# A change to a kernel

A Trainium2 kernel in raw Bass. Each change is traced through the code before it is run; then its result is given, and at the end why.

## The inputs

From the reference program:

~~~python
kernel_name = 'mk_early_fusion_d1_tok_img1024_r4_fcc297'
~~~

The reference program's inputs, by name, type and shape:

~~~text
x: float32 [32, 96, 96, 3]
txt: float32 [32, 77, 256]
L0_tok_W: float32 [256, 768]
L0_tok_b: float32 [256]
L0_attn_Wq: float32 [256, 256]
L0_attn_Wk: float32 [256, 256]
L0_attn_Wv: float32 [256, 256]
L0_attn_Wo: float32 [256, 256]
L0_ffn_phi_w: float32 [2048, 256]
L0_ffn_phi_b: float32 [2048]
L0_ffn_expert_w: float32 [64, 256, 256]
L0_ffn_expert_b: float32 [64, 256]
~~~

## The kernel

This version passes the check below. Parts that the changes do not touch are left out, as marked.

~~~python
import numpy as np
import concourse.bass as bass
from concourse import mybir
from contextlib import ExitStack
F32 = mybir.dt.float32
F32R = mybir.dt.float32r
ALU = mybir.AluOpType
ACT = mybir.ActivationFunctionType
AX_X = mybir.AxisListType.X
BATCH, PATCHES, WORDS, C = 32, 36, 77, 256
T = PATCHES + WORDS
TOKENS = BATCH * T
PDIM = 16 * 16 * 3
KP = PDIM // 128
KC = C // 128
HEADS, DH = 16, 16
EXPERTS, SLOTS = 64, 32
E = EXPERTS * SLOTS
EB = E // 128
EPB = 128 // SLOTS
# ... lines 21 to 24 left out
FULL_TILES = TOKENS // 128
SHORT = TOKENS - FULL_TILES * 128
TILES = FULL_TILES + 1
COMBINE_RING = 4
TG = 4
class Count:
    def __init__(self, k, per, rest):
        self.k, self.per, self.rest = k, per, rest
# ... lines 33 to 40 left out
def val(n):
    return n if isinstance(n, int) else n.k * n.per + n.rest
def head_of(g, j):
    return 8 * (g // 2) + 2 * j + g % 2
def embed(nc, ctx, lasting, patches, wt, bias_row, emb, loads, identity, ident):
    tiles = BATCH * PATCHES // 128
    BANKS = 4
    turn = {-4: range(0, 1), -3: range(1, 3), -2: range(3, 6), -1: range(6, tiles), 0: range(0)}
    sb = lambda name, shape, dt=F32: ctx.enter_context(nc.sbuf_tensor(f"embed_{name}", shape, dt, side="right"))
    sem = lambda name: lasting.enter_context(nc.semaphore(f"embed_{name}"))
# ... lines 51 to 61 left out
    ident_in = sem("ident_in")
# ... lines 63 to 65 left out
    emb_out = [sem("emb_out0"), sem("emb_out1"), sem("emb_out2")]
    def sync(sp, b):
        if b == -4:
            for i in range(2):
                part = slice(i * KP // 2, (i + 1) * KP // 2)
# ... lines 71 to 135 left out
def attend(nc, ctx, lasting, embedded, emb_out, begun, ident_in, first_tile, emb, txt, rope_cos, rope_sin, identity, ident, wqk, wv, wo, phi, slot_bias, phi_parts, h2):
# ... lines 137 to 139 left out
    sb = lambda name, shape, dt=F32: ctx.enter_context(nc.sbuf_tensor(f"attend_{name}", shape, dt))
    pb = lambda name, shape: ctx.enter_context(nc.psum_tensor(f"attend_{name}", shape, F32))
    sem = lambda name: lasting.enter_context(nc.semaphore(f"attend_{name}"))
# ... lines 143 to 147 left out
    stats, mv, rstd = sb("stats", [T, 6]), sb("mv", [T, 2]), sb("rstd", [T, 1])
    power, eps = sb("power", [T, 1]), sb("eps", [T, 1])
    xn = [sb(f"xn{i}", [T, C]) for i in range(2)]
    xt_hi = [sb(f"xt_hi{i}", [128, KC, T], F32R) for i in range(2)]
    xt_lo = [sb(f"xt_lo{i}", [128, KC, T], F32R) for i in range(2)]
# ... lines 153 to 165 left out
    phi_raw, phi_drop = sb("phi_raw", [128, KC, E]), sb("phi_drop", [128, E])
    PIECES = 4
# ... lines 168 to 178 left out
    HALF = GROUPS // 2
    tables_in = sem("tables_in")
    phi_in, phi_sub_ok, phi_hi_ok, phi_lo_ok = sem("phi_in"), sem("phi_sub_ok"), sem("phi_hi_ok"), sem("phi_lo_ok")
    h_ld = [sem("h_ld0"), sem("h_ld1")]
    hr_ld = [sem("hr_ld0"), sem("hr_ld1")]
    h2_out = [sem("h2_out0"), sem("h2_out1")]
    consts, values_clear, pads_ok, stack_clear = sem("consts"), sem("values_clear"), sem("pads_ok"), sem("stack_clear")
    stats_ok, mv_ok, xn_ok = sem("stats_ok"), sem("mv_ok"), sem("xn_ok")
    var_ok, rstd_ok = sem("var_ok"), sem("rstd_ok")
    xt_ps_ok, xt_hi_ok, xt_lo_ok = sem("xt_ps_ok"), sem("xt_hi_ok"), sem("xt_lo_ok")
# ... lines 189 to 191 left out
    score_ok, max_ok, qmax_ps_ok, qmax_ok = sem("score_ok"), sem("max_ok"), sem("qmax_ps_ok"), sem("qmax_ok")
# ... lines 193 to 195 left out
    wo_ok, h2_ok = sem("wo_ok"), sem("h2_ok")
# ... lines 197 to 199 left out
    def steps(eng, step, enter, follow, last=BATCH + 2):
        def straight(b):
            step(b, lambda n: (b + n) // 2, b % 2, [0 <= b + n < BATCH for n in (3, 2, 1, 0, -1, -2)])
        for b in range(-3, 5):
            if b <= 0:
                enter(eng, b)
            straight(b)
        with eng.Fori(0, (BATCH - 8) // 2) as k:
            for c in (5, 6):
                step(Count(k, 2, c), lambda n, c=c: Count(k, 1, (c + n) // 2), c % 2, [True] * 6)
        for b in range(BATCH - 3, last):
            straight(b)
            follow(eng, b)
    def sync(sp, follow):
# ... lines 214 to 217 left out
        def step(b, half, par, flags):
            normalises, projects, turns, scores, finishes, adds = flags
            if normalises and (not isinstance(b, int) or b + 5 < BATCH):
                sp.wait_ge(xn_ok, val(b + 4))
                load(h_in, h_ld, b + 5, 1 - par)
            if adds:
                sp.wait_ge(h2_ok, val(b - 1))
                sp.dma_start(h2[bass.ds(val((b - 2) * T), T), :], h_out[par][:]).then_inc(h2_out[par], 16)
            if scores:
                load(h_res, hr_ld, b, par)
# ... lines 228 to 249 left out
    def vector(dve, follow, rest):
# ... lines 251 to 266 left out
        def add(b, half, par, turns):
            dve.wait_ge(wo_ok, val(b - 1))
            dve.wait_ge(v_ok, val(b + 2) if turns else BATCH)
            dve.wait_ge(hr_ld[par], val(32 * (half(-2) + 1)))
            if not isinstance(b, int) or b >= 4:
                dve.wait_ge(h2_out[par], val(16 * half(-2)))
            nc.vector.tensor_tensor(h_out[par][:], wo_ps, h_res[par][:], ALU.add).then_inc(h2_ok, 1)
        def low(b, normalises):
            dve.wait_ge(ont_hi_ok, val(b))
            dve.wait_ge(xt_hi_ok, val(b + 4) if normalises else BATCH)
            nc.vector.tensor_tensor(ont_lo[:], ont_ps, ont_hi[:].bitcast(F32), ALU.subtract).then_inc(ont_lo_ok, 1)
        def step(b, half, par, flags):
# ... lines 279 to 299 left out
            if projects:
# ... lines 301 to 306 left out
                for e in range(2):
                    last = nc.vector.tensor_tensor(
# ... lines 309 to 325 left out
    def gpsimd(pool, follow):
# ... lines 327 to 333 left out
        def step(b, half, par, flags):
            normalises, projects, turns, scores, finishes, adds = flags
            if normalises:
                pool.wait_ge(mv_ok, val(b + 4))
                nc.gpsimd.tensor_tensor(mv[:, 1:2], mv[:, 1:2], eps[:], ALU.add).then_inc(var_ok, 1)
                pool.wait_ge(var_ok, val(b + 4))
                nc.gpsimd.tensor_tensor(rstd[:], mv[:, 1:2], power[:], ALU.pow).then_inc(rstd_ok, 1)
            if projects:
                pool.wait_ge(rope_ok, val(b + 3))
                if scores:
                    pool.wait_ge(qmax_ps_ok, val(b + 1))
                by_parity = lambda t, s: t[:, HEADS * s:HEADS * (s + 1)].rearrange("p (a j e) d -> p a j e d", j=GH, e=2)
                for s in range(2):
                    for e in range(2):
                        dst = stack[par][:, s].rearrange("p (a e j) r -> p a e j r", e=2, j=GH)[:, :, e, :, 0:DH]
                        nc.gpsimd.tensor_tensor(dst, by_parity(rope_a, s)[:, :, :, e], by_parity(rope_b, s)[:, :, :, e],
                                                ALU.add).then_inc(stack_ok, 1)
            if isinstance(b, int) and 0 <= b < PIECES:
                pool.wait_ge(phi_in, 80)
                i = b
                rows = slice(0, 128 if i < PIECES // KC else 127)
                part = slice(i * KC * E // PIECES % E, i * KC * E // PIECES % E + KC * E // PIECES)
                nc.gpsimd.tensor_tensor(piece(phi_raw, i)[rows], piece(phi_raw, i)[rows], phi_drop[rows, part],
                                        ALU.subtract).then_inc(phi_sub_ok, 1)
            if isinstance(b, int) and 1 <= b <= PIECES:
                i = b - 1
                pool.wait_ge(phi_hi_ok, i + 1)
                nc.gpsimd.tensor_tensor(piece(phi_lo, i), piece(phi_raw, i), piece(phi_hi, i).bitcast(F32),
                                        ALU.subtract).then_inc(phi_lo_ok, 1)
        e_gpsimd(pool, -4)
        steps(pool, step, e_gpsimd, follow)
    def scalar(act, follow, rest):
# ... lines 366 to 372 left out
        def exp_half(b, i):
            act.wait_ge(shifted_ok, val(b + 1))
            wait_for(act, pv_ok, b)
            part = slice(HALF * i, HALF * (i + 1))
# ... lines 377 to 387 left out
        def step(b, half, par, flags):
# ... lines 389 to 426 left out
    def tensor(pe, follow, ahead, rest):
# ... lines 428 to 475 left out
        def step(b, half, par, flags):
# ... lines 477 to 517 left out
            if normalises:
                pe.wait_ge(xn_ok, val(b + 4))
                wait_for(pe, h2_ok, b - 1)
                wait_for(pe, v_ok, b + 2)
                for k in range(KC):
                    last = nc.tensor.transpose(xt_ps[:, k, :], xn[1 - par][:, 128 * k:128 * k + 128], ident[0:T, 0:T])
                last.then_inc(xt_ps_ok, 1)
            if scores:
                if turns:
                    pe.wait_ge(k_ok, val(b + 2))
                pe.wait_ge(v_ok, val(b + 1))
                for g in range(GROUPS):
                    pe.wait_ge(exp_ok, val(2 * b + g // HALF + 1))
                    last = weigh_values(par, g)
                last.then_inc(pv_ok, 1)
# ... lines 533 to 540 stand in the diff
    sb = lambda name, shape, dt=F32: ctx.enter_context(nc.sbuf_tensor(f"slots_{name}", shape, dt))
    pb = lambda name, shape: ctx.enter_context(nc.psum_tensor(f"slots_{name}", shape, F32))
    sem = lambda name: ctx.enter_context(nc.semaphore(f"slots_{name}"))
    RING = 2 * TG
    NB = 4
    XB = EXPERTS // NB
    UNITS = EB // 2
    PER = UNITS // TG
    CT_STORES = 2 * EPB
    LAST = TILES - 1
    bank = lambda c: slice(c * XB, (c + 1) * XB)
    shalf = lambda i: slice(i * SLOTS // 2, (i + 1) * SLOTS // 2)
    nhalf = lambda i: slice(i * EXPERTS // 2, (i + 1) * EXPERTS // 2)
# ... lines 554 to 558 left out
    behind = [sb(f"disp{i}", [128, EXPERTS, SLOTS]) for i in range(TG + 1, RING)]
    with ExitStack() as first:
        group = [first.enter_context(nc.sbuf_tensor(f"slots_disp{i}", [128, EXPERTS, SLOTS], F32)) for i in range(TG, 0, -1)]
    hi, lo = [[sb(f"{part}{i}", [128, EB, 128], F32R) for i in range(2)] for part in ("hi", "lo")]
    ct = [sb(f"ct{i}", [128, EB, 128]) for i in range(2)]
    disp = [sb("disp0", [128, EXPERTS, SLOTS]), *group[::-1], *behind]
    h_t = [sb(f"h_t{i}", [128, C]) for i in range(2)]
    xn = [sb(f"xn{i}", [128, C + 1]) for i in range(2)]
    x = [sb(f"x{i}", [128, C]) for i in range(RING)]
# ... lines 568 to 573 stand in the diff
    e_stats, e_mv, e_rstd = sb("e_stats", [128, EB, 6]), sb("e_mv", [128, EB, 2]), sb("e_rstd", [128, EB])
    e_power = sb("e_power", [128, EB])
    part_sum = [sb(f"part_sum{i}", [128, 2, C]) for i in range(2)]
    logits = pb("logits", [128, EXPERTS, SLOTS])
    p_turn = [pb(f"p_turn{i}", [128, 4, 128]) for i in range(2)]
    p_sum = [pb(f"p_sum{i}", [128, 2, C]) for i in range(2)]
    w = w_slots + [disp[i][:].rearrange("p n s -> p (n s)").rearrange("p (j k c) -> p j k c", j=EPB, k=KC)
                   for i in (5, 6, 7, 0)]
    WRING = len(w)
    xst = [t[:, 0:C].rearrange("p (k c) -> p k c", k=KC) for t in xn]
    y = [t[:] for t in h_t]
    flat = logits[:].rearrange("p n s -> p (n s)")
    p_t = [flat[:, 512 * i:512 * i + 256].rearrange("p (k c) -> p k c", k=KC) for i in range(2)]
    p_y = [flat[:, 512 * (2 + i):512 * (2 + i) + C] for i in range(2)]
    as_weights = lambda t: t.rearrange("p (b c) -> p b c", c=128)
    raw = ([as_weights(comb[i][:].rearrange("p s n -> p (s n)")) for i in (1, 0)] + [ct[i][:] for i in (1, 0)])
# ... lines 590 to 595 stand in the diff
    xt_ps_ok, xt_hi_ok, xt_lo_ok = sem("xt_ps_ok"), sem("xt_hi_ok"), sem("xt_lo_ok")
    logit_ok, dmax_ok, dsub_ok, cmax_ok, csub_ok = sem("logit_ok"), sem("dmax_ok"), sem("dsub_ok"), sem("cmax_ok"), sem("csub_ok")
    dexp_ok, cexp_ok, dsum_ok, csum_ok = sem("dexp_ok"), sem("cexp_ok"), sem("dsum_ok"), sem("csum_ok")
    drec_ok, crec_ok, disp_ok, comb_ok = sem("drec_ok"), sem("crec_ok"), sem("disp_ok"), sem("comb_ok")
    kept_ok, copied_ok = sem("kept_ok"), sem("copied_ok")
    ct_ps_ok, ct_ok, sum_ok, acc_ok = sem("ct_ps_ok"), sem("ct_ok"), sem("sum_ok"), sem("acc_ok")
# ... lines 602 to 607 left out
    hi_ok, lo_ok, mm_ok, half_ok, o_ok = sem("hi_ok"), sem("lo_ok"), sem("mm_ok"), sem("half_ok"), sem("o_ok")
    st = [sem("st0"), sem("st1")]
    static = lambda t: isinstance(t, int)
    rows_of = lambda t: SHORT if static(t) and t == 0 else 128
    first_row = lambda t: 0 if static(t) and t == 0 else t * 128 - (128 - SHORT)
# ... lines 613 to 620 stand in the diff
                step(Count(k, RING, c), lambda n, c=c: Count(k, TG, (c + n) // 2), c)
        for t in range(LAST - RING + 1, LAST + 1):
            step(t, lambda n: (t + n) // 2, t)
    def lead(eng, b, start, begin):
        if b == start:
            eng.wait_ge(phi_lo_ok, pieces)
            begin()
    def turns(eng, step):
# ... lines 629 to 642 left out
    def own_sums(t):
        return static(t) and t == LAST
    def summed_before(t, c):
        return 2 * t - 2 - 2 * ((c - 1) % TG)
    FINAL = PER * LAST
    def sync(sp, attend):
        def load(t, par):
            sp.dma_start(h_t[par][0:rows_of(t)], h2[bass.ds(val(first_row(t)), rows_of(t)), :]).then_inc(h_ld[par], 16)
        def begin():
# ... lines 652 to 657 stand in the diff
            sp.wait_ge(ct_ok, val(4 * (t + 1)))
            to = ct_dram[bass.ds(val(t * 128), 128), :, 0:rows].rearrange("(j b h) i w -> h j i b w", j=EPB, h=2)
            for h in range(2):
                for j in range(EPB):
                    start = 64 * h + j
                    sp.dma_start(to[h, j], ct[par][start:start + 4 * EB - 3:4, :, 0:rows]).then_inc(ct_st[par], 16)
        def load_expert(i):
            if i >= WRING:
                sp.wait_ge(y_ps_ok, i - WRING + 1)
            sp.dma_start(w[i % WRING], wexp[i]).then_inc(w_in[i % WRING], 16)
        def load_weights(n, c, rows):
            t = 0 if static(n) and n == FULL_TILES else n + 1
            sp.dma_start(raw[c][:, :, 0:rows], ct_dram[bass.ds(val(t * 128), 128), :, 0:rows]).then_inc(w_ld[c], 16)
# ... lines 671 to 673 left out
        def step(t, half, c):
            if static(t) and t < -1:
                return
            if not static(t) or t + 3 < TILES:
                sp.wait_ge(x_ok, val(t + 2))
                load(t + 3, (c + 3) % 2)
            if static(t) and t == LAST:
                sp.wait_ge(logit_ok, NB * TILES)
                for i in range(2 * KC):
                    load_expert(i)
                sp.wait_ge(sum_ok, FINAL)
                for i in range(2 * KC, WRING):
                    load_expert(i)
            if not static(t) or t >= 1:
                store(t - 1, (c + 1) % 2)
# ... lines 689 to 719 left out
    def vector(dve, attend):
# ... lines 721 to 726 left out
        def norm(n, par, rows, half):
            dve.wait_ge(h_ld[par], val(16 * (half + 1)))
            nc.vector.bn_stats(stats[0:rows], h_t[par][0:rows]).then_inc(stats_ok, 1)
            dve.drain()
            nc.vector.bn_aggr(mv[0:rows], stats[0:rows]).then_inc(mv_ok, 1)
        def norm_end(n, par, rows):
            dve.wait_ge(rstd_ok, val(n + 1))
            wait_for(dve, kept_ok, n - 1)
            wait_for(dve, xt_ps_ok, n - 1)
            nc.vector.tensor_scalar(xn[par][0:rows, 0:C], h_t[par][0:rows], mv[0:rows, 0:1], rstd[0:rows],
                                    ALU.subtract, ALU.mult).then_inc(x_ok, 1)
        def keep_sum(s, u):
            part = xacc[:, 2 * u:2 * u + 2, :]
# ... lines 740 to 742 left out
            nc.vector.tensor_tensor(part, p_sum[u % 2][:], part, ALU.add).then_inc(acc_ok, 1)
        def combine_sum(n, par, rows):
            dve.wait_ge(cexp_ok, val(2 * (n + 1)))
            wait_for(dve, comb_ok, n)
            nc.vector.reduce_sum(csum[0:rows, 0], comb[par % 2][0:rows], AX_X).then_inc(csum_ok, 1)
            dve.wait_ge(csum_ok, val(n + 1))
            nc.vector.reciprocal(csum[0:rows, 1], csum[0:rows, 0]).then_inc(crec_ok, 1)
        def dispatch_in(t, c, rows, b):
            dve.wait_ge(logit_ok, val(NB * t + b + 1))
            nc.vector.reduce_max(dmax[0:rows, bank(b)], logits[0:rows, bank(b), :], AX_X).then_inc(dmax_ok, 1)
            dve.wait_ge(dmax_ok, val(NB * t + b + 1))
            if b == 0 and (not static(t) or t >= RING):
                dve.wait_ge(sum_ok, val(summed_before(t, c)))
# ... lines 756 to 765 stand in the diff
            nc.vector.reduce_max(cmax[0:rows], comb[c % 2][0:rows], AX_X).then_inc(cmax_ok, 1)
        def dispatch_sum(t, c, rows):
            dve.wait_ge(dexp_ok, val(2 * (t + 1)))
            wait_for(dve, disp_ok, t)
# ... lines 770 to 783 stand in the diff
                norm(t + 2, c % 2, rows_of(t + 2), half(2))
            if static(t) and t == LAST:
                dve.wait_ge(disp_ok, LAST)
                for i in range(2):
                    dve.wait_ge(dexp_ok, 2 * LAST + i + 1)
                    nc.vector.reduce_sum(dsum[:, 0, nhalf(i)], disp[c % RING][:, nhalf(i), :], AX_X).then_inc(dsum_ok, 1)
                    dve.wait_ge(dsum_ok, LAST + i + 1)
                    nc.vector.reciprocal(dsum[:, 1, nhalf(i)], dsum[:, 0, nhalf(i)]).then_inc(drec_ok, 1)
                keep_sum(*sums(t, c)[0])
            combine_max(t, c, rows)
            if ahead:
                norm_end(t + 2, c % 2, rows_of(t + 2))
            if static(t) and t == LAST:
                keep_sum(*sums(t, c)[1])
                return
            dispatch_sum(t, c, rows)
            for s, u in sums(t, c) if own_sums(t) else []:
                keep_sum(s, u)
# ... lines 802 to 830 stand in the diff
            part = xacc[:, 2 * u:2 * u + 2, :]
            dve.wait_ge(sum_ok, FINAL + u + 1)
            dve.wait_ge(add_ok, min(FINAL - UNITS + u + 1, FINAL - 2))
            nc.vector.tensor_tensor(part, p_sum[u % 2][:], part, ALU.add).then_inc(last_ok, 1)
            dve.wait_ge(last_ok, u + 1)
            nc.vector.tensor_scalar(part, part, CLIP_LO, CLIP_HI, ALU.max, ALU.min).then_inc(clip_ok, 1)
# ... lines 837 to 885 left out
    def gpsimd(pool, attend):
# ... lines 887 to 889 left out
        def add_sum(s, u):
            pool.wait_ge(acc_ok, val(s + 1))
            pool.wait_ge(add_ok, val(s - UNITS + 1))
            part = xacc[:, 2 * u:2 * u + 2, :]
            nc.gpsimd.tensor_tensor(part, part, part_sum[u % 2][:], ALU.add).then_inc(add_ok, 1)
        def step(t, half, c):
            live, nxt, ahead = flags(t)
# ... lines 897 to 907 stand in the diff
            if last:
                for i in range(2):
                    pool.wait_ge(drec_ok, LAST + i + 1)
# ... lines 911 to 917 stand in the diff
                    nc.gpsimd.tensor_tensor(m, m, cmax[0:rows, shalf(i)].unsqueeze(2).broadcast_to([rows, SLOTS // 2, EXPERTS]),
                                            ALU.subtract).then_inc(csub_ok, 1)
                if not last:
                    pool.wait_ge(drec_ok, val(t + 1))
                    d = disp[c % RING][0:rows]
                    nc.gpsimd.tensor_tensor(d, d, dsum[0:rows, 1].unsqueeze(2).broadcast_to([rows, EXPERTS, SLOTS]),
                                            ALU.mult).then_inc(disp_ok, 1)
                if units:
                    add_sum(*units[1])
                pool.wait_ge(crec_ok, val(t + 1))
                m = comb[c % 2][0:rows]
                nc.gpsimd.tensor_tensor(m, m, csum[0:rows, 1].unsqueeze(2).broadcast_to([rows, SLOTS, EXPERTS]),
                                        ALU.mult).then_inc(comb_ok, 1)
# ... lines 931 to 937 left out
        def deviation(u):
            part = slice(2 * u, 2 * u + 2)
# ... lines 940 to 943 left out
        def low_part(i):
            pool.wait_ge(y_hi_ok, i + 1)
            nc.gpsimd.tensor_tensor(y_lo[:, i], y[i % 2], y_hi[:, i].bitcast(F32), ALU.subtract).then_inc(y_lo_ok, 1)
# ... lines 947 to 953 left out
        def send(n, turn, c, rows):
            t = 0 if static(n) and n == FULL_TILES else n + 1
            pool.wait_ge(o_ok, val(n + 1))
            pool.dma_start(out[bass.ds(val(first_row(t)), rows), :], o[c % 2][0:rows]).then_inc(st[c % 2], 16)
        turns(pool, send)
# ... lines 959 to 965 stand in the diff
            nc.scalar.activation(ct[par][:, 4 * q:4 * q + 4, 0:rows_of(t)], p_turn[q % 2][:, :, 0:rows_of(t)],
                                 ACT.Copy).then_inc(ct_ok, 1)
        def keep_sum(s, u):
            act.wait_ge(sum_ok, val(s + 1))
            if static(s) and s < UNITS:
                if s == 0:
                    for i in range(2):
                        act.wait_ge(h2_out[i], 16 * (BATCH // 2))
                nc.scalar.activation(xacc[:, 2 * u:2 * u + 2, :], p_sum[u % 2][:], ACT.Copy).then_inc(acc_ok, 1)
                return
            act.wait_ge(add_ok, val(s - 1))
            nc.scalar.activation(part_sum[u % 2][:], p_sum[u % 2][:], ACT.Copy).then_inc(acc_ok, 1)
        def step(t, half, c):
            live, nxt, ahead = flags(t)
            rows, nrows = rows_of(t), rows_of(t + 1)
# ... lines 981 to 983 left out
            def exp_half(buf, cut, before, per, done, i):
                act.wait_ge(before, val(2 * per * t + per * (i + 1)))
                part = buf[0:rows, cut(i), :]
# ... lines 987 to 1012 left out
            if weights:
                keep_quarter(t - 1, (c + 1) % 2, half(-1), 0)
                keep_quarter(t - 1, (c + 1) % 2, half(-1), 1)
                if units and not filling:
                    keep_sum(*units[1])
            for i in range(2):
                if live and not filling:
                    exp_half(comb[c % 2], shalf, csub_ok, 1, cexp_ok, i)
                if weights:
                    keep_quarter(t - 1, (c + 1) % 2, half(-1), 2 + i)
# ... lines 1023 to 1050 stand in the diff
            act.wait_ge(norm_ok, 2 * u + 2)
            part = xacc[:, 2 * u:2 * u + 2, :]
            nc.scalar.activation(part, part, ACT.Tanh).then_inc(tanh_ok, 1)
        def keep_turned(i):
            act.wait_ge(t_ps_ok, i + 1)
            wait_for(act, y_ps_ok, i - 1)
            nc.scalar.activation(xst[i % 2], p_t[i % 2], ACT.Copy).then_inc(t_ok, 1)
        def high_part(i):
            act.wait_ge(y_ok, i + 1)
            nc.scalar.activation(y_hi[:, i], y[i % 2], ACT.Copy).then_inc(y_hi_ok, 1)
# ... lines 1061 to 1090 left out
    def tensor(pe, attend):
        def turn_x(t, c, nrows):
            pe.wait_ge(x_ok, val(t + 2))
            if static(t) and t == -1:
                pe.wait_ge(qmax_ok, BATCH)
            wait_for(pe, ct_ok, 4 * (t - 2) + 3)
            for k in range(KC):
# ... lines 1098 to 1109 stand in the diff
                last = nc.tensor.transpose(p_turn[q % 2][:, i, 0:rows], weights[:, 128 * e:128 * e + 128],
                                           ident[0:rows, 0:rows])
            last.then_inc(ct_ps_ok, 1)
        def add_products(u, tiles, newest):
            for i in range(2):
                e = 2 * u + i
# ... lines 1116 to 1124 stand in the diff
                group = (c - 1) // TG
                tiles = [(0, SHORT)] if c <= TG else [(d % RING, 128) for d in range(TG * group - TG + 1, TG * group + 1)]
                done = t - (c - 1) % TG
                if u == 0 and c > TG:
                    pe.wait_ge(disp_ok, val(done - 1))
                pe.wait_ge(kept_ok, val(done))
# ... lines 1131 to 1139 stand in the diff
                for i, (a, wt) in enumerate(((xt_hi, phi_hi), (xt_hi, phi_lo), (xt_lo, phi_hi))):
                    for k in range(KC):
                        last = nc.tensor.matmul(out_b, a[:, k, 0:nrows], wt[:, k, cols], start=i == 0 and k == 0,
                                                stop=i == 2 and k == KC - 1)
                last.then_inc(logit_ok, 1)
        def step(t, half, c):
            live, nxt, ahead = flags(t)
            nrows = rows_of(t + 1)
            if nxt:
                turn_x(t, c, nrows)
            early = static(t) and t <= TG
            if nxt and early:
                multiply_logits(t, nrows, range(NB))
            multiply_group(t, c)
            woven = nxt and not early
            if not static(t) or t >= 1:
                turn_weights(t - 1, c + 1, 0)
                turn_weights(t - 1, c + 1, 1)
                for q in (2, 3):
                    if woven:
                        multiply_logits(t, nrows, [q - 2])
# ... lines 1161 to 1178 stand in the diff
            pe.wait_ge(disp_ok, TILES - 1)
            pe.wait_ge(kept_ok, TILES)
            if u < 2:
                pe.wait_ge(acc_ok, FINAL + u - 1)
            else:
                pe.wait_ge(last_ok, u - 1)
            add_products(u, last_group, TILES + (u >= UNITS // 2)).then_inc(sum_ok, 1)
        def turn(i):
            pe.wait_ge(tanh_ok, i // 2 + 1)
            if i < 2:
                pe.wait_ge(copied_ok, NB * TILES)
# ... lines 1190 to 1241 left out
def program(nc, patches, txt, wt, tok_b, wqk, wv, wo, phi, phi_b, wexp, ebias, rope_cos, rope_sin, identity, out):
    emb = nc.dram_tensor("emb", (BATCH * PATCHES, C), F32, kind="Internal").ap()
    h2 = nc.dram_tensor("h2", (TOKENS, C), F32, kind="Internal").ap()
    ct = nc.dram_tensor("combine_t", (TILES * 128, EB, 128), F32, kind="Internal").ap()
    def parts(ctx, name, shape):
        return [ctx.enter_context(nc.sbuf_tensor(f"{name}_{part}", shape, F32R)) for part in ("hi", "lo")]
    with (nc.sbuf_tensor("ident", [128, 128], F32) as ident, ExitStack() as whole):
        with ExitStack() as shared:
            phi_parts = parts(shared, "phi", [128, KC, E])
        w_slots = [whole.enter_context(nc.sbuf_tensor(f"expert_w{i}", [128, EPB, KC, C], F32))[:] for i in range(2 * KC)]
        with ExitStack() as first:
            wqk_parts = parts(first, "wqk", [128, KC, 2 * C])
            wv_parts = parts(first, "wv", [128, KC, C])
# ... lines 1255 to 1264 stand in the diff
            @block.sync
            def _(sp):
                s_sync(sp, a_sync)
            @block.vector
            def _(dve):
                s_vector(dve, a_vector)
            @block.gpsimd
# ... lines 1272 to 1279 left out
def kernel(x, txt, L0_tok_W, L0_tok_b, L0_attn_Wq, L0_attn_Wk, L0_attn_Wv, L0_attn_Wo, L0_ffn_phi_w, L0_ffn_phi_b,
# ... lines 1281 to 1284 left out
    x, txt = np.asarray(x), np.asarray(txt)
    patches = x.reshape(BATCH, 6, 16, 6, 16, 3).transpose(0, 1, 3, 2, 4, 5).reshape(-1, 128, KP, 128).transpose(0, 3, 2, 1)
    def lead(w, k):
        w = np.asarray(w)
        return w.reshape(w.shape[0], k, 128).transpose(2, 1, 0)
    order = [head_of(g, j) for g in range(GROUPS) for j in range(GH)]
    wo = np.asarray(L0_attn_Wo).reshape(C, HEADS, DH)[:, order, :].reshape(C, C)
    wexp = np.asarray(L0_ffn_expert_w).reshape(EB, EPB, KC, 128, C).transpose(0, 3, 1, 2, 4)
    ebias = np.asarray(L0_ffn_expert_b).reshape(EB, EPB, C).transpose(1, 0, 2)
# ... lines 1294 to 1311 left out
~~~

## The check

Each version is built for the chip and then run in the instruction-level simulator with its race detector on. The run must end, and the outputs must be finite and agree with the reference within bounds. A version can fail by a data race, a semaphore race, a deadlock, NaN or inf, wrong values, a read of memory that it has not written, or a refusal by the build. The simulator fills memory that was never written with NaN and refuses most reads of bytes that still belong to an earlier tile.

## Change 1, to the kernel above

~~~diff
--- before.py
+++ after.py
@@ -533,8 +533,8 @@
         e_tensor(pe, -4)
         steps(pe, step, e_tensor, follow, BATCH)
         rest(lambda: turn_values(BATCH, False), lambda b: project_out(b + 2), lambda: turn_back(BATCH, False))
-    return (sync, vector, gpsimd, scalar, tensor), (phi_lo_ok, PIECES), (qmax_ok, h2_ok, h2_out)
-def slots(nc, ctx, h2, phi, ident, ct_dram, ebias, wexp, w_slots, out, weights_split, attended):
+    return (sync, vector, gpsimd, scalar, tensor), (phi_lo_ok, PIECES), (qmax_ok, h2_ok, h2_out), phi_raw
+def slots(nc, ctx, h2, phi, phi_raw, ident, ct_dram, ebias, wexp, w_slots, out, weights_split, attended):
     phi_hi, phi_lo = phi
     phi_lo_ok, pieces = weights_split
     qmax_ok, h2_ok, h2_out = attended
@@ -568,6 +568,7 @@
     stats, mv, rstd, power = sb("stats", [128, 6]), sb("mv", [128, 2]), sb("rstd", [128, 1]), sb("power", [128, 1])
     eps = sb("eps", [128, 1])
     xt_hi, xt_lo = sb("xt_hi", [128, KC, 128], F32R), sb("xt_lo", [128, KC, 128], F32R)
+    short_x = sb("short_x", [128, KC, SHORT])
     dmax, cmax = sb("dmax", [128, EXPERTS]), sb("cmax", [128, SLOTS])
     dsum, csum = sb("dsum", [128, 2, EXPERTS]), sb("csum", [128, 2, SLOTS])
     comb = [sb(f"comb{i}", [128, SLOTS, EXPERTS]) for i in range(2)]
@@ -590,6 +591,9 @@
     h_res = [x[i] for i in (5, 6, 7, 0)]
     o = [sb(f"o{i}", [128, C]) for i in range(2)]
     p_o = [p_turn[i][:].rearrange("p b c -> p (b c)") for i in range(2)]
+    QUARTERS = 128 // SHORT
+    short_disp, short_comb = disp[0][:, 0:EXPERTS // QUARTERS, :], comb[0][:, 0:SLOTS // QUARTERS, :]
+    short_in = sem("short_in")
     consts = sem("consts")
     h_ld, ct_st = [sem("h_ld0"), sem("h_ld1")], [sem("ct_st0"), sem("ct_st1")]
     stats_ok, mv_ok, var_ok, rstd_ok, x_ok = sem("stats_ok"), sem("mv_ok"), sem("var_ok"), sem("rstd_ok"), sem("x_ok")
@@ -613,8 +617,8 @@
     def wait_for(eng, which, n):
         if not static(n) or n > 0:
             eng.wait_ge(which, val(n))
-    def steps(eng, step):
-        for t in range(1, TG + 1):
+    def steps(eng, step, first=1):
+        for t in range(first, TG + 1):
             step(t, lambda n: (t + n) // 2, t)
         with eng.Fori(0, (LAST - TG) // RING - 1) as k:
             for c in range(TG + 1, TG + 1 + RING):
@@ -652,6 +656,8 @@
             for i in range(2):
                 sp.wait_ge(h2_out[i], 32)
             load(0, 0)
+            for q in range(1, QUARTERS):
+                sp.dma_start(h_t[0][SHORT * q:SHORT * (q + 1)], h2[0:SHORT, :]).then_inc(short_in, 16)
             load(1, 1)
         def store(t, par):
             rows = rows_of(t)
@@ -756,10 +762,9 @@
             nc.vector.tensor_tensor(disp[c % RING][0:rows, bank(b), :], logits[0:rows, bank(b), :],
                                     dmax[0:rows, bank(b)].unsqueeze(2).broadcast_to([rows, XB, SLOTS]),
                                     ALU.subtract).then_inc(dsub_ok, 1)
-        def low_turned(n, rows):
+        def low_turned(n):
             dve.wait_ge(xt_hi_ok, val(n + 1))
-            nc.vector.tensor_tensor(xt_lo[:, :, 0:rows], p_turn[0][:, 0:KC, 0:rows],
-                                    xt_hi[:, :, 0:rows].bitcast(F32), ALU.subtract).then_inc(xt_lo_ok, 1)
+            nc.vector.tensor_tensor(xt_lo[:], p_turn[0][:, 0:KC], xt_hi[:].bitcast(F32), ALU.subtract).then_inc(xt_lo_ok, 1)
         def combine_max(t, c, rows):
             dve.wait_ge(copied_ok, val(NB * (t + 1)))
             wait_for(dve, csub_ok, 2 * t)
@@ -770,14 +775,23 @@
             nc.vector.reduce_sum(dsum[0:rows, 0], disp[c % RING][0:rows], AX_X).then_inc(dsum_ok, 1)
             dve.wait_ge(dsum_ok, val(t + 1))
             nc.vector.reciprocal(dsum[0:rows, 1], dsum[0:rows, 0]).then_inc(drec_ok, 1)
-        def step(t, half, c):
+        def short_sum():
+            dve.wait_ge(cexp_ok, 2)
+            nc.vector.reduce_sum(csum[:, 0, 0:SLOTS // QUARTERS], short_comb, AX_X).then_inc(csum_ok, 1)
+            dve.wait_ge(csum_ok, 1)
+            nc.vector.reciprocal(csum[:, 1, 0:SLOTS // QUARTERS], csum[:, 0, 0:SLOTS // QUARTERS]).then_inc(crec_ok, 1)
+        def step(t, half, c, after=(lambda: None, lambda: None)):
             live, nxt, ahead = flags(t)
-            rows, nrows = rows_of(t), rows_of(t + 1)
-            dispatch_in(t, c, rows, 0)
-            dispatch_in(t, c, rows, 1)
-            combine_sum(t - 1, c + 1, rows_of(t - 1))
+            rows = rows_of(t)
+            for b in range(2):
+                dispatch_in(t, c, rows, b)
+                after[b]()
+            if static(t) and t == 1:
+                short_sum()
+            else:
+                combine_sum(t - 1, c + 1, rows_of(t - 1))
             if nxt:
-                low_turned(t + 1, nrows)
+                low_turned(t + 1)
             dispatch_in(t, c, rows, 2)
             dispatch_in(t, c, rows, 3)
             if ahead:
@@ -802,29 +816,35 @@
         def follow(dve, b):
             lead(dve, b, BATCH - 3, begin)
             if b == BATCH - 3:
-                norm(0, 0, SHORT, 0)
+                dve.wait_ge(short_in, 16 * (QUARTERS - 1))
+                norm(0, 0, 128, 0)
             if b == BATCH - 2:
-                norm_end(0, 0, SHORT)
+                norm_end(0, 0, 128)
                 norm(1, 1, 128, 0)
             if b == BATCH - 1:
                 norm_end(1, 1, 128)
         def rest(finish, add, low):
-            low_turned(0, SHORT)
-            dispatch_in(0, 0, SHORT, 0)
+            experts, slots_ = EXPERTS // QUARTERS, SLOTS // QUARTERS
+            dve.wait_ge(logit_ok, NB // 2)
+            nc.vector.reduce_max(dmax[:, 0:experts], logits[:, bank(2), :], AX_X).then_inc(dmax_ok, NB)
+            dve.wait_ge(dmax_ok, NB)
+            nc.vector.tensor_tensor(short_disp, logits[:, bank(2), :],
+                                    dmax[:, 0:experts].unsqueeze(2).broadcast_to([128, experts, SLOTS]),
+                                    ALU.subtract).then_inc(dsub_ok, NB)
             finish()
-            dispatch_in(0, 0, SHORT, 1)
+            low_turned(1)
+            norm(2, 0, 128, 1)
+            dve.wait_ge(copied_ok, NB)
+            nc.vector.reduce_max(cmax[:, 0:slots_], short_comb, AX_X).then_inc(cmax_ok, 1)
+            norm_end(2, 0, 128)
             add(BATCH - 2)
-            dispatch_in(0, 0, SHORT, 2)
-            low()
-            dispatch_in(0, 0, SHORT, 3)
-            low_turned(1, 128)
-            add(BATCH - 1)
-            norm(2, 0, 128, 1)
-            combine_max(0, 0, SHORT)
-            norm_end(2, 0, 128)
-            dispatch_sum(0, 0, SHORT)
+            dve.wait_ge(dexp_ok, 2)
+            nc.vector.reduce_sum(dsum[:, 0, 0:experts], short_disp, AX_X).then_inc(dsum_ok, 1)
+            dve.wait_ge(dsum_ok, 1)
+            nc.vector.reciprocal(dsum[:, 1, 0:experts], dsum[:, 0, 0:experts]).then_inc(drec_ok, 1)
+            step(1, lambda n: (1 + n) // 2, 1, (low, lambda: add(BATCH - 1)))
         attend(dve, follow, rest)
-        steps(dve, step)
+        steps(dve, step, 2)
         combine_sum(LAST, LAST, 128)
         def gather(u):
             blocks = range(2 * u, 2 * u + 2)
@@ -897,11 +917,10 @@
             rows = rows_of(t)
             units = [] if own_sums(t) or static(t) and t <= TG else sums(t, c)
             if ahead:
-                arows = rows_of(t + 2)
                 pool.wait_ge(mv_ok, val(t + 3))
-                nc.gpsimd.tensor_tensor(mv[0:arows, 1:2], mv[0:arows, 1:2], eps[0:arows], ALU.add).then_inc(var_ok, 1)
+                nc.gpsimd.tensor_tensor(mv[0:128, 1:2], mv[0:128, 1:2], eps[0:128], ALU.add).then_inc(var_ok, 1)
                 pool.wait_ge(var_ok, val(t + 3))
-                nc.gpsimd.tensor_tensor(rstd[0:arows], mv[0:arows, 1:2], power[0:arows], ALU.pow).then_inc(rstd_ok, 1)
+                nc.gpsimd.tensor_tensor(rstd[0:128], mv[0:128, 1:2], power[0:128], ALU.pow).then_inc(rstd_ok, 1)
             if units:
                 add_sum(*units[0])
             last = static(t) and t == LAST
@@ -911,7 +930,21 @@
                     d = disp[c % RING][:, nhalf(i), :]
                     nc.gpsimd.tensor_tensor(d, d, dsum[:, 1, nhalf(i)].unsqueeze(2).broadcast_to([128, EXPERTS // 2, SLOTS]),
                                             ALU.mult).then_inc(disp_ok, 1)
-            if live:
+            if static(t) and t == 0:
+                experts, slots_ = EXPERTS // QUARTERS, SLOTS // QUARTERS
+                pool.wait_ge(cmax_ok, 1)
+                nc.gpsimd.tensor_tensor(short_comb, short_comb,
+                                        cmax[:, 0:slots_].unsqueeze(2).broadcast_to([128, slots_, EXPERTS]),
+                                        ALU.subtract).then_inc(csub_ok, 2)
+                pool.wait_ge(drec_ok, 1)
+                nc.gpsimd.tensor_tensor(short_disp, short_disp,
+                                        dsum[:, 1, 0:experts].unsqueeze(2).broadcast_to([128, experts, SLOTS]),
+                                        ALU.mult).then_inc(disp_ok, 1)
+                pool.wait_ge(crec_ok, 1)
+                nc.gpsimd.tensor_tensor(short_comb, short_comb,
+                                        csum[:, 1, 0:slots_].unsqueeze(2).broadcast_to([128, slots_, EXPERTS]),
+                                        ALU.mult).then_inc(comb_ok, 1)
+            elif live:
                 pool.wait_ge(cmax_ok, val(t + 1))
                 for i in range(2):
                     m = comb[c % 2][0:rows, shalf(i), :]
@@ -959,7 +992,15 @@
         pool.wait_ge(st[0], 16 * ((TILES + 1) // 2))
         pool.wait_ge(st[1], 16 * (TILES // 2))
     def scalar(act, attend):
+        def keep_short():
+            act.wait_ge(ct_ps_ok, 4)
+            nc.scalar.activation(ct[0][:, :, 0:SHORT].rearrange("p (q i) w -> p i q w", q=QUARTERS),
+                                 p_turn[0][:].rearrange("p i (q w) -> p i q w", q=QUARTERS), ACT.Copy).then_inc(ct_ok, 4)
         def keep_quarter(t, par, half, q):
+            if static(t) and t == 0:
+                if q == 0:
+                    keep_short()
+                return
             act.wait_ge(ct_ps_ok, val(4 * t + q + 1))
             if q == 0 and (not static(t) or t >= 2):
                 act.wait_ge(ct_st[par], val(CT_STORES * 16 * half))
@@ -1023,28 +1064,21 @@
             if units and filling:
                 for s, u in units:
                     keep_sum(s, u)
-        def high_turned(n, rows):
-            act.wait_ge(xt_ps_ok, n + 1)
-            nc.scalar.activation(xt_hi[:, :, 0:rows], p_turn[0][:, 0:KC, 0:rows], ACT.Copy).then_inc(xt_hi_ok, 1)
-        def copy_bank(b):
-            act.wait_ge(dsub_ok, b + 1)
-            nc.scalar.activation(comb[0][0:SHORT, :, bank(b)], logits[0:SHORT, bank(b), :].rearrange("p n s -> p s n"),
-                                 ACT.Copy).then_inc(copied_ok, 1)
         def rest(keep_values, high):
-            high_turned(0, SHORT)
+            act.wait_ge(xt_ps_ok, 1)
+            nc.scalar.activation(short_x[:], p_turn[0][:, 0:KC, 0:SHORT], ACT.Copy).then_inc(xt_hi_ok, 1)
             keep_values()
-            nc.scalar.activation(x[0][0:SHORT], xn[0][0:SHORT, 0:C], ACT.Copy).then_inc(kept_ok, 1)
-            copy_bank(0)
-            copy_bank(1)
+            nc.scalar.activation(x[0][:], xn[0][:, 0:C], ACT.Copy).then_inc(kept_ok, 1)
+            act.wait_ge(xt_ps_ok, 2)
+            nc.scalar.activation(xt_hi[:], p_turn[0][:, 0:KC], ACT.Copy).then_inc(xt_hi_ok, 1)
+            act.wait_ge(dsub_ok, NB)
+            nc.scalar.activation(short_disp, short_disp, ACT.Exp).then_inc(dexp_ok, 2)
+            act.wait_ge(logit_ok, NB)
+            nc.scalar.activation(short_comb, logits[:, bank(3), :].rearrange("p n s -> p (n s)").rearrange(
+                "p (n s) -> p s n", s=SLOTS // QUARTERS), ACT.Copy).then_inc(copied_ok, NB)
+            act.wait_ge(csub_ok, 2)
+            nc.scalar.activation(short_comb, short_comb, ACT.Exp).then_inc(cexp_ok, 2)
             high()
-            copy_bank(2)
-            high_turned(1, 128)
-            copy_bank(3)
-            for buf, cut, subtracted, per, done in ((disp[0], nhalf, dsub_ok, 2, dexp_ok), (comb[0], shalf, csub_ok, 1, cexp_ok)):
-                for i in range(2):
-                    act.wait_ge(subtracted, per * (i + 1))
-                    part = buf[0:SHORT, cut(i), :]
-                    nc.scalar.activation(part, part, ACT.Exp).then_inc(done, 1)
         attend(act, lambda eng, b: lead(eng, b, BATCH - 3, lambda: None), rest)
         steps(act, step)
         def tanh(u):
@@ -1098,12 +1132,23 @@
                 last = nc.tensor.transpose(p_turn[0][:, k, 0:nrows], xn[(c + 1) % 2][0:nrows, 129 * k:129 * k + 128],
                                            ident[0:nrows, 0:nrows])
             last.then_inc(xt_ps_ok, 1)
+        def turn_short():
+            pe.wait_ge(comb_ok, 1)
+            pe.wait_ge(xt_lo_ok, 2)
+            for i in range(4):
+                last = nc.tensor.transpose(p_turn[0][:, i, :], short_comb.rearrange("p s n -> p (s n)")[:, 128 * i:128 * i + 128],
+                                           ident[:, :])
+            last.then_inc(ct_ps_ok, 4)
         def turn_weights(t, c, q):
+            if static(t) and t == 0:
+                if q == 0:
+                    turn_short()
+                return
             rows = rows_of(t)
             weights = comb[c % 2][0:rows].rearrange("p s n -> p (s n)")
             if q == 0:
                 pe.wait_ge(comb_ok, val(t + 1))
-                pe.wait_ge(xt_lo_ok, val(t + 3) if not static(t) or t + 2 < TILES else TILES)
+                pe.wait_ge(xt_lo_ok, val(t + 2) if not static(t) or t + 2 < TILES else TILES - 1)
             wait_for(pe, ct_ok, 4 * t + q - 1)
             for i in range(4):
                 e = 4 * q + i
@@ -1116,9 +1161,12 @@
                 for n, (d, rows) in enumerate(tiles):
                     if i == 0 and n == len(tiles) - 1:
                         pe.wait_ge(disp_ok, val(newest))
+                    part, block = slice(0, rows), e
+                    if rows == SHORT:
+                        part, block = slice(SHORT * (e // QUARTERS), SHORT * (e // QUARTERS + 1)), e % QUARTERS
                     last = nc.tensor.matmul(p_sum[u % 2][:, i, :],
-                                            disp[d][0:rows].rearrange("p n s -> p (n s)")[:, 128 * e:128 * e + 128],
-                                            x[d][0:rows], start=n == 0, stop=n == len(tiles) - 1)
+                                            disp[d][part].rearrange("p n s -> p (n s)")[:, 128 * block:128 * block + 128],
+                                            x[d][part], start=n == 0, stop=n == len(tiles) - 1)
             return last
         def multiply_group(t, c):
             for s, u in sums(t, c):
@@ -1131,9 +1179,14 @@
                 wait_for(pe, acc_ok, s - 1)
                 add_products(u, tiles, done).then_inc(sum_ok, 1)
         def multiply_logits(t, nrows, banks):
-            pe.wait_ge(xt_lo_ok, val(t + 2))
+            pe.wait_ge(xt_lo_ok, val(t + 1))
             for b in banks:
-                if not static(t) or t >= 0:
+                if static(t) and t == 0:
+                    if b == 2:
+                        pe.wait_ge(dsub_ok, NB)
+                    if b == 3:
+                        pe.wait_ge(copied_ok, NB)
+                else:
                     pe.wait_ge(copied_ok, val(NB * t + b + 1))
                 out_b = logits[0:nrows, bank(b), :]
                 cols = slice(512 * b, 512 * (b + 1))
@@ -1161,18 +1214,25 @@
                     turn_weights(t - 1, c + 1, q)
             if woven:
                 multiply_logits(t, nrows, [2, 3])
+        def short_logits(b, columns):
+            pe.wait_ge(xt_hi_ok, 1)
+            for k in range(KC):
+                for q in range(QUARTERS):
+                    last = nc.tensor.matmul(logits[SHORT * q:SHORT * (q + 1), bank(b), :].rearrange("p n s -> p (n s)"),
+                                            short_x[:, k, :], columns(q, phi_raw[:, k]), start=k == 0, stop=k == KC - 1)
+            last.then_inc(logit_ok, NB // 2)
         def rest(turn_values, project_out, turn_back):
-            multiply_logits(-1, SHORT, [0])
+            short_logits(2, lambda q, w: w[:, 512 * q:512 * (q + 1)])
+            turn_x(0, 0, 128)
             turn_values()
-            multiply_logits(-1, SHORT, [1])
+            short_logits(3, lambda q, w: w.rearrange("p (n s) -> p n s", s=SLOTS)[:, :, SLOTS // QUARTERS * q:SLOTS // QUARTERS * (q + 1)])
             project_out(BATCH - 2)
-            multiply_logits(-1, SHORT, [2])
+            multiply_logits(0, 128, [0])
             turn_back()
-            multiply_logits(-1, SHORT, [3])
-            turn_x(0, 0, 128)
+            multiply_logits(0, 128, [1])
             project_out(BATCH - 1)
-            multiply_logits(0, 128, range(NB))
-        attend(pe, lambda eng, b: lead(eng, b, BATCH - 3, lambda: None), lambda: turn_x(-1, -1, SHORT), rest)
+            multiply_logits(0, 128, [2, 3])
+        attend(pe, lambda eng, b: lead(eng, b, BATCH - 3, lambda: None), lambda: turn_x(-1, -1, 128), rest)
         pe.wait_ge(h2_ok, BATCH)
         steps(pe, step)
         def products(u):
@@ -1255,10 +1315,10 @@
             wo_parts = parts(first, "wo", [128, KC, C])
             embedded, emb_out, begun, ident_in, first_tile = embed(nc, first, whole, patches, wt, tok_b, emb,
                                       [(wqk, *wqk_parts), (wv, *wv_parts), (wo, *wo_parts)], identity, ident)
-            attended, weights_split, ends = attend(nc, first, whole, embedded, emb_out, begun, ident_in, first_tile, emb, txt, rope_cos,
+            attended, weights_split, ends, phi_raw = attend(nc, first, whole, embedded, emb_out, begun, ident_in, first_tile, emb, txt, rope_cos,
                                                    rope_sin, identity, ident, wqk_parts, wv_parts, wo_parts, phi, phi_b,
                                                    phi_parts, h2)
-        routed = slots(nc, whole, h2, phi_parts, ident, ct, ebias, wexp, w_slots, out, weights_split, ends)
+        routed = slots(nc, whole, h2, phi_parts, phi_raw, ident, ct, ebias, wexp, w_slots, out, weights_split, ends)
         with nc.Block() as block:
             a_sync, a_vector, a_gpsimd, a_scalar, a_tensor = attended
             s_sync, s_vector, s_gpsimd, s_scalar, s_tensor = routed
~~~

### Trace

**1. Hunks in order.**
- `attend` also returns `phi_raw`, and `slots` takes it.
- New `short_x` [128,2,32] is 256 bytes per partition.
- `QUARTERS`, `short_disp`, `short_comb` and `short_in` are new.
- `steps` takes `first`.
- SP adds three loads of h2[0:32] into `h_t[0]`.
- `low_turned` covers 128 columns and is no longer called for tile 0.
- `short_sum` is added, and DVE `step` gains `after`.
- DVE `rest` is rewritten: short tile on 128 partitions, then `step(1)` with `low` and `add` inside.
- Pool widens the norm and gets a t=0 branch.
- ACT adds `keep_short` and a new `rest`.
- PE adds `turn_short` and quadrant operands in `add_products`, moves `xt_lo_ok` counts down by one, adds `short_logits`, and uses logits bank order 2, 3, 0, 1, 2, 3.
- `program` passes `phi_raw`.

**2. Constants.** TOKENS = 3616, so FULL_TILES = 28, SHORT = 32, TILES = 29, QUARTERS = 4. `short_disp` is [128,16,32], and `short_comb` is [128,8,64].

**3. Load and norm of tile 0.** `load(0, 0)` fills partitions 0..31; q = 1, 2, 3 fill 32..127. DVE waits `short_in` at 48, the full total of three, and `h_ld[0]` at 16. All 128 rows are written before `bn_stats`. SP refills `h_t[0]` with tile 2 after `x_ok` 1, by which time norm 0 has read it. The pool branch covers 128 rows, matching `norm_end(0, 0, 128)`.

**4. Is `phi_raw` the right matrix?** Pool subtracts `phi_drop` in place, `phi_hi` follows, and `phi_lo` is `phi_raw` minus `phi_hi`. So hi + lo equals `phi_raw` up to rounding. PE has passed `phi_lo_ok` at `pieces` in `lead`, which follows both `phi_hi_ok` and the subtraction. Content and producer order are right.

**5. Short logits.** For bank 2, quadrant q gets columns 512q..512q+511, experts 16q..16q+15. For bank 3 it gets slots 8q..8q+7 of every expert, 64·8 = 512 columns, n major. The ACT view `"p (n s) -> p s n"` with s=8 yields [128,8,64], equal to `short_comb`. Outputs start at partitions 0, 32, 64, 96, legal column tiles. With k outside and q inside, four groups are open in one bank; the Trainium skill's PSUM page says `first_mm` clears only the bank in the quadrants written, so the four do not disturb one another. Each output fills exactly one bank. Operands are both F32 in SBUF.

**6. Semaphores.** `short_logits` increments `logit_ok` by 2 twice: 4. Tile 1 bank 0 makes 5, which `dispatch_in(1, …, 0)` awaits. `dmax_ok` and `dsub_ok` go to 4, `dexp_ok` 2, `copied_ok` 4, `csub_ok` 2, `cexp_ok` 2, `ct_ps_ok` 4, `ct_ok` 4: the old totals. `xt_lo_ok` is one lower: tile 1 makes 1, awaited as t+1 with t=0; tile 2 makes 2, awaited by `turn_short`. At the end TILES-1 = 28. Do compute increments above 1 get refused? The Trainium skill's overview speaks of steps of 1 for compute, yet no printed line shows a builder check; this remains a small risk.

**7. Deadlock, PE against the rest.** PE: `short_logits(2)` needs `xt_hi_ok` 1; `turn_x(0)` needs `x_ok` 2 from `follow`. Then come `turn_values`, bank 3, and `project_out(30)`. Bank 0 needs `xt_lo_ok` 1, after `finish` on DVE and `xt_hi_ok` 2 on ACT, whose predecessors are `keep_values` and the kept copy. ACT reaches `high` after `csub_ok` 2, which needs `cmax_ok`, itself after `norm(2)` and `copied_ok` 4. None of these needs `high`. DVE `add(30)` needs `project_out(30)`, already ahead of bank 0. `low` needs `high`, then `project_out(31)`, then `add(31)`, then `short_sum`, then `crec_ok` for pool. PE needs `comb_ok` only in step 1. There is no cycle among the printed waits.

**8. `p_turn[0]`.** Tile 0's transpose is read only by ACT into `short_x`; PE waited `xt_hi_ok` 1 before `turn_x(0)`. Tile 1's is read by ACT and DVE; `multiply_logits(0)` waited `xt_lo_ok` 1 before `turn_x(1)`. `turn_short` waits `xt_lo_ok` 2. `turn_x(2)` waits `ct_ok` 3, met only by `keep_short`'s 4. `turn_weights(1, …, 0)` waits 3 as well.

**9. Banks 2 and 3 reused.** DVE alone reads short bank 2 and PE waits `dsub_ok` 4; ACT alone reads short bank 3 and PE waits `copied_ok` 4. Banks 0 and 1 have no short contents, so their missing wait costs nothing.

**10. Products.** Block e sits in partition group e//4, local block e%4, as step 5 placed it. `x[0]` is kept on all 128 partitions, so K=32 operands share start partitions. Both i of one u use the same row tile (2u and 2u+1 have the same quotient by 4), and a bank is reused only after `acc_ok`; no two row tiles meet in one bank.

**11. Combine transpose.** Column 128i+p of quadrant q is slot 8q+(128i+p)//64, global block 4q+i. `keep_short` maps "(q i)" to i, q from free index 32q+w. `ct[0]` therefore holds the old layout, written before `ct_ok` 4 lets SP store.

**12. Small state.** `norm_end(2)` waits `kept_ok` 1 and `xt_ps_ok` 1 before writing `xn[0]`. `cmax` is rewritten after `csub_ok` 2, `dsum` after `disp_ok` 1, `csum` after `comb_ok` 1.

**13. Does anything overwrite `phi_raw` early?** Its stack closed before `slots` allocates, so its bytes are shared. `comb[0]` and `disp[1]` are first written after `logit_ok` 4 and 5, beyond the last `phi_raw` read. `disp[0]` is written after `logit_ok` 2, while bank 3 may still read `phi_raw`; `h_t`, `xn`, `x[0]` and `xt_hi` are written earlier still. Whether they overlap depends on sizes in lines 143-147, 153-165 and 554-558, which are left out. The printed order puts `disp[0]` and the small buffers above 72 KiB of `behind`, `group` and `ct`, which favours separation but does not prove it.

**14. `disp[1]` against attention's tail.** Dispatch of tile 1 now precedes `low` and `add(BATCH - 1)`. An overlap with `ont_lo` or `h_out` would be newly exposed. Their addresses are again left out; `disp[1]` is highest of `group`, while wqk, wv and wo are lowest in attention's area.

**15. PSUM tenants.** Bank 2 now precedes `turn_values`, and bank 3 precedes `turn_back`. If the tenants are the scores, they are finished, since every `weigh_values` waited `exp_ok`. The allocation lines are left out, so no collision can be shown.

**16. Weighing.** Arithmetic, counts and printed orders agree. The riskiest new access is the late read of `phi_raw`: its content is closed by the `phi_lo_ok` wait, and most later writers by `logit_ok`. The unseen layouts leave a data race as the main alternative, with no fault demonstrated. The forecast is a pass with moderate confidence.

Verdict before the run: it passes the check (chance of passing: 66 in 100).

### Result

The version passed the check.

## Why change 1 passed

A near version read memory that it had not written, or went out of bounds:

~~~text
RuntimeError: Attempt to read data for sbuf tensor slots_rstd (id: 95) accessed memory that's potentially conflicting with
  - embed_warm (line 49, 
~~~

From that version to this one:

~~~diff
--- before.py
+++ after.py
@@ -918,9 +918,8 @@
             units = [] if own_sums(t) or static(t) and t <= TG else sums(t, c)
             if ahead:
-                arows = rows_of(t + 2)
                 pool.wait_ge(mv_ok, val(t + 3))
-                nc.gpsimd.tensor_tensor(mv[0:arows, 1:2], mv[0:arows, 1:2], eps[0:arows], ALU.add).then_inc(var_ok, 1)
+                nc.gpsimd.tensor_tensor(mv[0:128, 1:2], mv[0:128, 1:2], eps[0:128], ALU.add).then_inc(var_ok, 1)
                 pool.wait_ge(var_ok, val(t + 3))
-                nc.gpsimd.tensor_tensor(rstd[0:arows], mv[0:arows, 1:2], power[0:arows], ALU.pow).then_inc(rstd_ok, 1)
+                nc.gpsimd.tensor_tensor(rstd[0:128], mv[0:128, 1:2], power[0:128], ALU.pow).then_inc(rstd_ok, 1)
             if units:
                 add_sum(*units[0])
~~~

Tile 0 has only 32 real rows, but the change normalises it on 128 partitions: `norm_end(0, 0, 128)` reads `rstd[0:rows]` with rows = 128. Its producer is the Pool step with t + 2 = 0, where `rows_of(0)` is SHORT = 32.

In the near version `arows` was therefore 32. Pool wrote `rstd` on partitions 0 to 31 and raised `rstd_ok` to 1. DVE's wait passed, and the `tensor_scalar` read 96 partitions of `rstd` that no instruction had yet written as part of that tensor. The message names `slots_rstd` conflicting with `embed_warm`, whose bytes likely still lay there. The same hunk would also have left eps out of `mv[32:128, 1:2]`.

The line that keeps this version right is `nc.gpsimd.tensor_tensor(rstd[0:128], mv[0:128, 1:2], power[0:128], ALU.pow)`. Its input is whole too: three extra loads fill `h_t[0]` rows 32 to 127, DVE waits `short_in` at 48, and `norm(0, 0, 128)` writes 128 rows of `mv`. The writers of `eps` and `power` are left out; the pass shows their rows were readable.

In the kernel before the change, `norm_end(0, 0, SHORT)` read just the 32 rows that Pool wrote. The rule, that most reads must lie within what was written as part of that same tensor, comes from the check and the message.

The trace in hindsight. The forecast was right. Step 3 decided it: "The pool branch covers 128 rows, matching `norm_end(0, 0, 128)`" is the exact difference from the near version, though step 16 ranked `phi_raw` as riskier.

Two statements are too wide. Step 14: "Dispatch of tile 1 now precedes `low`". Bank 0 alone precedes `low`; banks 0 and 1 precede `add(BATCH - 1)`, and banks 2 and 3 follow both. Step 7: "PE needs `comb_ok` only in step 1". `turn_weights` waits for it in later steps as well; step 1 holds the first wait. Step 13 also errs on `xt_hi`: it is not written "earlier still" than the `logit_ok` 2 point. ACT waits `xt_ps_ok` 2 for it, and PE issues that transpose after `short_logits` on bank 2.

Steps 13 to 15 rested on left-out layouts, and step 15 guessed at tenants. The pass settles those races and step 6's doubt about increments above 1 for the check; a chip was not run.

To carry over. When a short tile is widened to all 128 partitions, follow each per-partition statistic to its producer on the other engine and check its row slice for that tile, since a semaphore wait says nothing about how many rows were written.
